# A change to a kernel

A Trainium2 kernel in raw Bass. Each change is traced through the code before it is run; then its result is given, and at the end why.

## The inputs

From the reference program:

~~~python
kernel_name = 'mk_gps_d1_gnn_r32_d2af82'
~~~

The reference program's inputs, by name, type and shape:

~~~text
x: float32 [3125, 256]
src: int32 [53125]
dst: int32 [53125]
L0_gnn_W: float32 [256, 256]
L0_gnn_att_src: float32 [4, 64]
L0_gnn_att_dst: float32 [4, 64]
L0_gnn_bias: float32 [256]
L0_mix_W_qkv: float32 [256, 384]
L0_mix_W_out: float32 [128, 256]
L0_mix_b_out: float32 [256]
L0_ffn_Wg: float32 [256, 8]
L0_ffn_bg: float32 [8]
L0_ffn_W1: float32 [8, 256, 1024]
L0_ffn_b1: float32 [8, 1024]
L0_ffn_W2: float32 [8, 1024, 256]
L0_ffn_b2: float32 [8, 256]
~~~

## The kernel

This version passes the check below. Parts that the changes do not touch are left out, as marked.

~~~python
from contextlib import ExitStack
import concourse.bass as bass
from concourse import mybir
F32 = mybir.dt.float32
I32 = mybir.dt.int32
U32 = mybir.dt.uint32
ALU = mybir.AluOpType
ACT = mybir.ActivationFunctionType
AX = mybir.AxisListType
P = 128
N = 3125
D = 256
NT = -(-N // P)
# ... lines 14 to 16 left out
HEADS = 4
C = D // HEADS
ROW = D + HEADS
HID = 128
DH = HID // HEADS
E = 53125
ET = -(-E // P)
EQ = ET // 4
NB = NT
# ... lines 26 to 36 stand in the diff
NCHOICE = 2 * NT
UT = (2 * N + NX * (P - 1)) // P
MINPAIRS = -(-2 * N // (2 * P))
# ... lines 40 to 50 stand in the diff
    return n + UNROLL
def from_one(n):
    return n + 1
class Chain:
    def __init__(self, sem):
        self.sem, self.n = sem, 0
# ... lines 57 to 59 left out
def graph_layer(nc, x, src, dst, w_gat, att_src, att_dst, gat_bias, w_qkv, w_out, b_out,
                w_gate, b_gate, w1, b1, w2, b2, out):
    h_table = nc.dram_tensor("h_table", (NPAD, ROW), F32, kind="Internal").ap()
    visit_tile = nc.dram_tensor("visit_tile", (P * VCOL,), I32, kind="Internal").ap()
    visit_block = nc.dram_tensor("visit_block", (P * VCOL,), I32, kind="Internal").ap()
    xn_table = nc.dram_tensor("xn_table", (NPAD, D), F32, kind="Internal").ap()
    with ExitStack() as whole:
        def sem(name):
            return whole.enter_context(nc.semaphore(name))
        def sb(scope, name, shape, dtype=F32):
            return scope.enter_context(nc.sbuf_tensor(name, shape, dtype))
        bank = [whole.enter_context(nc.psum_tensor(f"bank{k}", [P, 512], F32)) for k in range(8)]
        ident = sb(whole, "ident", [P, P])
        ones = sb(whole, "ones", [P, P])
        xs = sb(whole, "xs", [P, NT, D])
        acc = sb(whole, "acc", [P, NB + 1, ROW])
        stats = sb(whole, "stats", [P, NT, 6])
        moments = sb(whole, "moments", [P, NT, 2])
        rstd = sb(whole, "rstd", [P, NT])
# ... lines 79 to 86 stand in the diff
        xnT = sb(whole, "xnT", [P, NT, D])
        w_mix = sb(whole, "w_mix", [P, KD, D])
        weights_in = sem("weights_in")
        bias_in = sem("bias_in")
        self_ready = sem("self_ready")
        waited = sem("waited")
        with ExitStack() as early:
            hs = sb(early, "hs", [P, NT, D + 2 * HEADS])
# ... lines 95 to 101 left out
            with ExitStack() as scope:
# ... lines 103 to 107 left out
                edge_i = sb(scope, "edge_i", [EQ, 2, 4 * P], I32)
                edge_f = sb(scope, "edge_f", [EQ, 2, 4 * P])
                block_lo = sb(scope, "block_lo", [P, NB])
                tile_id = sb(scope, "tile_id", [P, 4])
                has = sb(scope, "has", [EQ, 4, NB])
                has2 = sb(scope, "has2", [EQ, 4, NB])
# ... lines 114 to 119 stand in the diff
                visit_id = sb(scope, "visit_id", [P, VCOL])
                past = sb(scope, "past", [P, VCOL, NB])
                within = sb(scope, "within", [P, VCOL, NB])
                from_visit = sb(scope, "from_visit", [P, NB + 1])
                change = sb(scope, "change", [P, NB])
                vb = sb(scope, "vb", [P, VCOL])
                vt = sb(scope, "vt", [P, VCOL])
                vb_i = sb(scope, "vb_i", [P, VCOL], I32)
                vt_i = sb(scope, "vt_i", [P, VCOL], I32)
                chunk_sum = sb(scope, "chunk_sum", [1, 1])
                chunk_lo = sb(scope, "chunk_lo", [1, MAXCHUNK])
# ... lines 131 to 141 left out
                consts = sem("consts")
# ... lines 143 to 161 left out
                PAIRS = ((3, 4), (5, 6), (2, 7), (3, 4), (5, 6))
# ... lines 163 to 178 left out
                with nc.Block() as block:
                    @block.sync
                    def _(sp):
# ... lines 182 to 193 left out
                        with sp.Fori(0, NT) as t:
                            sp.wait_ge(h_copied, ahead(t + 1))
                            sp.dma_start(h_table.rearrange("(t p) r -> p t r", p=P)[:, bass.ds(t, 1), :],
                                         hs[:, bass.ds(t, 1), 0:ROW]).then_inc(h_stored, 16)
                        sp.wait_ge(visits_ready, 2)
                        sp.dma_start(visit_tile.rearrange("(p c) -> p c", c=VCOL), vt_i[:, :]).then_inc(visits_stored, 16)
                        sp.dma_start(visit_block.rearrange("(p c) -> p c", c=VCOL), vb_i[:, :]).then_inc(visits_stored, 16)
# ... lines 201 to 203 left out
                    def _(pool):
# ... lines 205 to 211 left out
                        pool.affine_select(out=ident[:, :], in_=ident[:, :], compare_op=ALU.not_equal, fill=1.0,
                                           base=0, pattern=[[-1, P]], channel_multiplier=1).then_inc(consts, 1)
                        pool.memset(ones[:, :], 1.0).then_inc(consts, 1)
                        pool.memset(eps_col[:, :], EPS).then_inc(consts, 1)
                        pool.iota(iota_row[:, :], [[1, P]], base=0, channel_multiplier=0,
                                  allow_small_or_imprecise_dtypes=True).then_inc(consts, 1)
# ... lines 218 to 230 stand in the diff
                        pool.affine_select(out=upto[:, :], in_=upto[:, :], compare_op=ALU.is_ge, fill=0.0,
                                           base=0, pattern=[[1, P]], channel_multiplier=-1).then_inc(visit_consts, 1)
                        pool.memset(from_visit[:, NB:NB + 1], 0.0).then_inc(visit_consts, 1)
                        pool.wait_ge(bias_in, 48)
                        for i in range(NR):
                            pool.wait_ge(xn_ready, (i + 1) * UNROLL)
                            some = xs[:, i * UNROLL:(i + 1) * UNROLL, :]
                            pool.tensor_tensor(some, some, b_o[:, :].unsqueeze(1).broadcast_to((P, UNROLL, D)),
                                               ALU.add).then_inc(x_biased, 1)
                        pool.wait_ge(x_biased, NR)
                    @block.scalar
                    def _(act):
# ... lines 243 to 250 left out
                        act.wait_ge(consts, CONSTS)
# ... lines 252 to 254 left out
                        def keep(t, k):
                            act.wait_ge(turned, ahead(t + 1))
                            rows_T = bank[k % 2][:, 0:D]
                            act.activation(xnT_slot[:, k, :], rows_T, ACT.Copy).then_inc(xnT_ready, 1)
                            act.activation(flat(xnT[:, bass.ds(t, 1), :]), rows_T, ACT.Copy).then_inc(xnT_kept, 1)
                        def step(i, k, last):
# ... lines 261 to 264 left out
                            act.activation(flat(kv[:, bass.ds(t, 1), 0:2 * HID]), bank[PAIRS[k][1]][:, 0:2 * HID],
                                           ACT.Copy).then_inc(kv_copied, 1)
# ... lines 267 to 272 left out
                    def _(pe):
                        pe.wait_ge(consts, CONSTS)
# ... lines 275 to 287 left out
                        def step(i, k, last):
# ... lines 289 to 297 left out
                            for c in range(KD):
                                mm = pe.matmul(bank[PAIRS[k][1]][:, 0:2 * HID], xnT_slot[:, k, c * P:(c + 1) * P],
                                               w_kv[:, c, :], start=(c == 0), stop=(c == KD - 1))
                            mm.then_inc(projected, 1)
                        def before(i):
                            if i == 3:
# ... lines 304 to 306 left out
                                pe.transpose(bank[2][0:NB, P:P + EQ], last_q[:, :], ident[0:EQ, 0:EQ]).then_inc(spans_turned, 1)
# ... lines 308 to 316 left out
                    def _(dve):
                        def statistics(i, k):
                            dve.bn_stats(stats[:, k, :], flat(xs[:, bass.ds(i * UNROLL + k, 1), :])).then_inc(stats_ready, 1)
# ... lines 320 to 330 left out
                        def normalise(t, k):
                            dve.wait_ge(turned, ahead(t + 1 - UNROLL))
                            dve.tensor_scalar(xn[:, k, :], flat(xs[:, bass.ds(t, 1), :]), moments[:, k, 0:1],
                                              rstd[:, k:k + 1], ALU.subtract, ALU.mult).then_inc(xn_ready, 1)
# ... lines 335 to 338 left out
                        dve.wait_ge(edges_in, 64)
                        for j in range(2):
                            dve.tensor_copy(edge_f[:, j, :], edge_i[:, j, :]).then_inc(edges_f, 1)
                        dve.wait_ge(edges_f, 2)
                        by_tile = edge_f[:, 1, :].rearrange("q (k e) -> q k e", e=P)
                        dve.tensor_reduce(tile_min[:, :], by_tile, AX.X, ALU.min).then_inc(edges_done, 1)
# ... lines 345 to 351 stand in the diff
                        normalise(1, 1)
                        dve.wait_ge(weights_in, 80)
                        for j in range(2):
                            if j:
                                dve.wait_ge(v1.sem, v1.n)
                            v1.done(dve.tensor_tensor(att_w[:, :, :], w_h[:, :, 0:D],
                                                      att[:, j:j + 1, :].broadcast_to((P, KD, D)), ALU.mult))
# ... lines 359 to 365 left out
                        def step(i, k, last):
# ... lines 367 to 377 left out
                            dve.tensor_copy(flat(hs[:, bass.ds(t, 1), :]), bank[PAIRS[k][0]][:, 0:D + 2 * HEADS]).then_inc(h_copied, 1)
                        upto_b, of_b, first_b = rows[:, 0:NB], rows[:, NB:2 * NB], rows[:, 2 * NB:3 * NB]
                        grid = (P, VCOL, NB)
                        ids = visit_id[:, :].unsqueeze(2).broadcast_to(grid)
                        def after(instruction):
                            v1.done(instruction)
                            dve.wait_ge(v1.sem, v1.n)
                        def before(i):
                            if i == 1:
# ... lines 387 to 394 left out
                                after(dve.tensor_tensor(has2[:, :, :], has[:, :, :], tile_id[0:EQ, :].unsqueeze(2).broadcast_to(wide), ALU.mult))
                                dve.tensor_reduce(last_q[:, :], has2[:, :, :].rearrange("q k b -> q b k"), AX.X, ALU.max)
                                after(dve.tensor_scalar(has[:, :, :], has[:, :, :], -BIG, BIG - 1.0, ALU.mult, ALU.add))
                                after(dve.tensor_tensor(has2[:, :, :], has[:, :, :], tile_id[0:EQ, :].unsqueeze(2).broadcast_to(wide), ALU.add))
                                dve.tensor_reduce(first_q[:, :], has2[:, :, :].rearrange("q k b -> q b k"), AX.X, ALU.min).then_inc(spans_ready, 1)
                            if i == 3:
                                dve.wait_ge(spans_turned, 1)
# ... lines 402 to 408 stand in the diff
                            if i == 4:
                                dve.wait_ge(rows_spread, 1)
                                after(dve.tensor_copy(rows[:, :], bank[2][:, 0:3 * NB]))
                                after(dve.tensor_scalar(chunk_lo[:, :], chunk_lo[:, :], rows[0:1, NB - 1:NB], None, ALU.is_lt))
# ... lines 413 to 419 stand in the diff
                                after(dve.tensor_tensor(past[:, :, :], ids, upto_b.unsqueeze(1).broadcast_to(grid), ALU.is_ge))
                            if k == 1:
                                dve.tensor_reduce(vb[:, :], past[:, :, :], AX.X, ALU.add)
                            if k == 2:
                                after(dve.tensor_tensor(within[:, :, :], past[:, :, :], change[:, :].unsqueeze(1).broadcast_to(grid), ALU.mult))
# ... lines 425 to 431 stand in the diff
                                dve.tensor_copy(vb_i[:, :], vb[:, :]).then_inc(visits_ready, 1)
                        rounds(dve, step, before, after_last)
                        dve.wait_ge(h_copied, ahead(NT))
            with ExitStack() as scope:
                kmax = sb(scope, "kmax", [P, HID])
# ... lines 437 to 474 left out
                with nc.Block() as block:
                    @block.gpsimd
                    def _(pool):
# ... lines 478 to 485 left out
                        pool.tensor_tensor(acc[:, 0:NB, 0:D].rearrange("p t (h c) -> p t h c", c=C),
                                           hs[:, :, 0:D].rearrange("p t (h c) -> p t h c", c=C),
                                           acc[:, 0:NB, D:ROW].unsqueeze(3).broadcast_to((P, NB, HEADS, C)), ALU.mult).then_inc(self_ready, 1)
                    @block.vector
                    def _(dve):
                        def after(instruction):
                            v2.done(instruction)
                            dve.wait_ge(v2.sem, v2.n)
                        dve.tensor_reduce(amax_p[:, :], hs[:, :, D:D + HEADS].rearrange("p t h -> p h t"), AX.X, ALU.max).then_inc(amax_ready, 1)
# ... lines 495 to 498 left out
                        dve.tensor_scalar(amax_d[:, :], ident[0:HEADS, 0:HEADS], amax_c[:, 0:1], None, ALU.mult).then_inc(amax_diag, 1)
                        dve.wait_ge(kmax_turned, 1)
                        after(dve.tensor_reduce(kcol[:, :], bank[0][:, 0:P], AX.X, ALU.max))
                        dve.tensor_scalar(kdiag[:, :], ident[:, :], kcol[:, 0:1], None, ALU.mult).then_inc(kdiag_ready, 1)
# ... lines 503 to 512 left out
                        dve.tensor_tensor(self_z[:, :, :], self_z[:, :, :], shift, ALU.subtract).then_inc(self_logits, 1)
                        dve.wait_ge(kmax_spread, 1)
                        for i in range(NR):
                            keys = kv[:, i * UNROLL:(i + 1) * UNROLL, 0:HID]
                            dve.tensor_tensor(keys, keys, bank[2][:, 0:HID].unsqueeze(1).broadcast_to((P, UNROLL, HID)),
                                              ALU.subtract).then_inc(keys_shifted, 1)
# ... lines 519 to 522 left out
                        dve.tensor_tensor(ctx[:, :], ctx[:, :], head_mask[:, :], ALU.mult).then_inc(ctx_ready, 1)
# ... lines 524 to 533 left out
                    def _(act):
                        act.wait_ge(self_logits, 1)
                        act.activation(acc[:, 0:NB, D:ROW], self_z[:, :, :], ACT.Exp).then_inc(self_exp, 1)
                        for i in range(NR):
                            keys = kv[:, i * UNROLL:(i + 1) * UNROLL, 0:HID]
                            act.wait_ge(keys_shifted, i + 1)
                            act.activation(keys, keys, ACT.Exp).then_inc(keys_exp, 1)
                    @block.tensor
                    def _(pe):
                        pe.wait_ge(amax_ready, 1)
                        pe.transpose(bank[1][0:HEADS, 0:P], amax_p[:, :], ident[:, :]).then_inc(amax_turned, 1)
# ... lines 545 to 547 left out
                        pe.matmul(bank[3][:, 0:HEADS], ones[0:HEADS, :], amax_d[:, :], start=True, stop=True).then_inc(amax_spread, 1)
# ... lines 549 to 553 left out
                        for t in range(NT):
# ... lines 555 to 557 left out
                            mm = pe.matmul(bank[0][:, 0:HID + 1], kv[0:n, t, 0:HID], kv[0:n, t, HID:2 * HID + 1],
                                           start=(t == 0), stop=(t == NT - 1))
                        mm.then_inc(ctx_summed, 1)
# ... lines 561 to 565 left out
                        pe.wait_ge(ctx_out_ready, 1)
                        pe.wait_ge(w_qT_ready, 1)
                        for c in range(KD):
                            mm = pe.matmul(bank[3][:, c * D:(c + 1) * D], w_qT[:, c * P:(c + 1) * P], ctx_out[:, :],
                                           start=True, stop=True)
                        mm.then_inc(w_mix_summed, 1)
# ... lines 572 to 585 stand in the diff
            hot_ready = sem("hot_ready")
            hot_turned = sem("hot_turned")
            hotT_ready = sem("hotT_ready")
            ad_ready = sem("ad_ready")
            logit_step = sem("logit_step")
            logits_ready = sem("logits_ready")
            exp_ready = sem("exp_ready")
            weighted = sem("weighted")
            summed = sem("summed")
            added = sem("added")
            def steps(eng, c, step):
                for r in range(RING):
                    step(c * NGRP + r, r, r, RING)
                with eng.Fori(1, NGRP // RING - 1) as i:
                    for r in range(RING):
                        step(c * NGRP + i * RING + r, i * RING + r, r, RING)
                for r in range(RING):
                    step(c * NGRP + NGRP - RING + r, NGRP - RING + r, r, RING - 1 - r)
            with nc.Block() as block:
                @block.sync
# ... lines 606 to 619 stand in the diff
                def _(pool):
                    for counts in (summed, added, logits_ready):
                        pool.sem_inc(counts, 1)
                    chunks = pool.value_load(chunks_i[0:1, 0:1], min_val=1, max_val=MAXCHUNK)
                    with pool.Fori(0, chunks) as c:
                        with pool.Fori(0, NGRP // RING) as i:
                            for r in range(RING):
                                pool.wait_ge(cols_ready, c * NGRP + i * RING + r + 1)
                                pool.sem_inc(waited, 1)
                                for j in range(G):
                                    pool.indirect_dma_start(gathered[:, r, j, :], None, h_table,
                                                            bass.IndirectOffsetOnAxis(ap=index[:, r, j:j + 1], axis=0)
                                                            ).then_inc(gather_done[r], 16)
# ... lines 633 to 649 stand in the diff
                        act.wait_ge(hot_turned, n)
                        act.activation(one_hotT[:, half, :, :].rearrange("p a b -> p (a b)"), turned_bank[half][:, :],
# ... lines 652 to 657 stand in the diff
                            act.wait_ge(ad_ready, from_one(n + 1))
                            turned_out(n + 3, r % 2)
                        if ahead >= LEAD:
                            free = n + LEAD - RING + 1 if not isinstance(s, int) or s >= RING else n - r + max(r + LEAD - RING + 1, 0)
                            columns(s + LEAD, (r + LEAD) % RING, free)
                        if ahead >= 1:
                            exps(n + 2, (r + 1) % RING)
                    with act.Fori(0, chunks) as c:
                        act.wait_ge(table_in, c * 32 + 32)
                        act.sem_inc(waited, 1)
                        for r in range(LEAD):
                            columns(r, r, c * NGRP)
                        turned_out(c * NGRP + 1, 0)
                        turned_out(c * NGRP + 2, 1)
                        exps(c * NGRP + 1, 0)
                        steps(act, c, step)
# ... lines 674 to 680 stand in the diff
                        for j in range(G):
                            tr = pe.transpose(turned_bank[half][:, j * P:(j + 1) * P], one_hot[:, r, j, :], ident[:, :])
                        tr.then_inc(hot_turned, 1)
# ... lines 684 to 728 stand in the diff
                            dve.wait_ge(ad_ready, from_one(n + 1))
                            dve.tensor_tensor(z[:, :, :], gathered[:, r, :, D:ROW], ad[:, :, 0:HEADS], ALU.add).then_inc(logit_step, 1)
                        elif part == 1:
                            dve.wait_ge(logit_step, n * 2 + 1)
                            dve.scalar_tensor_tensor(out=z[:, :, :], in0=z[:, :, :], scalar=SLOPE, in1=z[:, :, :],
                                                     op0=ALU.mult, op1=ALU.max).then_inc(logit_step, 1)
                        else:
# ... lines 736 to 788 stand in the diff
        tile_expert = sb(whole, "tile_expert", [P, UT], I32)
        slot_token = sb(whole, "slot_token", [P, UT])
        slot_read = sb(whole, "slot_read", [P, UT])
        slot_share = sb(whole, "slot_share", [P, UT])
        with ExitStack() as scope:
            w_g = sb(scope, "w_g", [P, KD, NX])
# ... lines 795 to 873 left out
            with nc.Block() as block:
# ... lines 875 to 894 left out
                def _(pool):
# ... lines 896 to 908 left out
                    pool.affine_select(out=before_row[:, :], in_=before_row[:, :], compare_op=ALU.is_ge, fill=0.0,
                                       base=-1, pattern=[[1, P]], channel_multiplier=-1).then_inc(pool3, 1)
                    pool.wait_ge(den_ready, 1)
                    pool.wait_ge(bias_in, 48)
                    for i in range(NR):
                        tiles = slice(i * UNROLL, (i + 1) * UNROLL)
                        sums = acc[:, tiles, 0:D].rearrange("p t (h c) -> p t h c", c=C)
                        pool.tensor_tensor(sums, sums, rden[:, tiles, :].unsqueeze(3).broadcast_to((P, UNROLL, HEADS, C)),
                                           ALU.mult).then_inc(gat_scaled, 1)
                        pool.wait_ge(gat_scaled, i + 1)
                        sums = acc[:, tiles, 0:D]
                        pool.tensor_tensor(sums, sums, gat_bias_sb[:, :].unsqueeze(1).broadcast_to((P, UNROLL, D)),
                                           ALU.add).then_inc(gat_ready, 1)
                    for m in range(NCHOICE // UNROLL):
# ... lines 923 to 927 left out
                        pool.tensor_tensor(what[m % 2][:, :, 1, :], in_tile[m % 2],
                                           share[:, m * UNROLL // NT, nodes].unsqueeze(2).broadcast_to(grid), ALU.mult).then_inc(what_ready, 1)
                @block.scalar
                def _(act):
                    def slots(i):
                        for k in range(UNROLL):
                            act.wait_ge(mixed, ahead(i * UNROLL + k + 1 - UNROLL))
                            act.activation(mix_slot[:, k, :], flat(xnT[:, bass.ds(i * UNROLL + k, 1), :]),
                                           ACT.Copy).then_inc(slot_ready, 1)
                    def finish(i):
# ... lines 938 to 941 left out
                        for b in range(TURN_BANKS):
                            act.wait_ge(turned2, i * TURN_BANKS + b + 1)
                            width = min(2, UNROLL - 2 * b) * D
                            act.activation(flat(xnT_slot[:, :, :])[:, 2 * b * D:2 * b * D + width], bank[b][:, 0:width],
                                           ACT.Copy).then_inc(xn2T_ready, 1)
# ... lines 947 to 953 left out
                    act.activation(ratio[:, :], ratio[:, :], ACT.Exp).then_inc(exp2_ready, 1)
                @block.tensor
                def _(pe):
                    def mix(i):
                        for k in range(UNROLL):
                            t = i * UNROLL + k
                            pe.wait_ge(slot_ready, t + 1)
                            pe.wait_ge(mix_added, from_one(i * UNROLL if k < 4 else t - 3))
                            for c in range(KD):
                                mm = pe.matmul(bank[3 + k % 4][:, 0:D], mix_slot[:, k, c * P:(c + 1) * P], w_mix[:, c, :],
                                               start=(c == 0), stop=(c == KD - 1))
                            mm.then_inc(mixed, 1)
                    def gates(i):
# ... lines 967 to 973 left out
                        for k in range(UNROLL):
                            if k % 2 == 0:
                                pe.wait_ge(xn2T_ready, i * TURN_BANKS + k // 2 + 1)
                            logits = bank[7][:, bass.ds((i * UNROLL + k) * NX, NX)]
                            for c in range(KD):
                                mm = pe.matmul(logits, xnT_slot[:, k, c * P:(c + 1) * P], w_g[:, c, :],
                                               start=(c == 0), stop=(c == KD - 1))
                            mm.then_inc(gated, 1)
# ... lines 982 to 1001 left out
                def _(dve):
                    def after(instruction):
                        v3.done(instruction)
                        dve.wait_ge(v3.sem, v3.n)
                    dve.reciprocal(rden[:, :, :], acc[:, 0:NB, D:ROW]).then_inc(den_ready, 1)
                    def add_mix(i):
                        for k in range(UNROLL):
# ... lines 1009 to 1011 left out
                            dve.tensor_tensor(row, row, bank[3 + k % 4][:, 0:D], ALU.add).then_inc(mix_added, 1)
                    def moments_of(i):
                        dve.wait_ge(gat_ready, i + 1)
                        dve.wait_ge(mix_added, from_one(i * UNROLL + UNROLL))
                        some = xs[:, bass.ds(i * UNROLL, UNROLL), :]
                        dve.scalar_tensor_tensor(out=some, in0=acc[:, bass.ds(i * UNROLL, UNROLL), 0:D], scalar=0.0, in1=some,
                                                 op0=ALU.max, op1=ALU.add).then_inc(x_step, 1)
                        dve.wait_ge(x_step, i + 1)
                        dve.sem_inc(waited, 1)
                        for k in range(UNROLL):
                            dve.bn_stats(stats[:, k, :], flat(xs[:, bass.ds(i * UNROLL + k, 1), :])).then_inc(stats2_ready, 1)
# ... lines 1023 to 1029 left out
                    def normalise(i):
# ... lines 1031 to 1036 left out
                        for k in range(UNROLL):
                            dve.tensor_scalar(xn[:, k, :], flat(xs[:, bass.ds(i * UNROLL + k, 1), :]), moments[:, k, 0:1],
                                              rstd[:, k:k + 1], ALU.subtract, ALU.mult).then_inc(xn2_ready, 1)
# ... lines 1040 to 1058 left out
                    dve.tensor_tensor(ratio[:, :], top[:, :, 1], top[:, :, 0], ALU.subtract).then_inc(ratio_ready, 1)
# ... lines 1060 to 1067 left out
                    dve.tensor_scalar(both, both, valid[:, 0:1], None, ALU.mult).then_inc(choice_ready, 1)
# ... lines 1069 to 1099 left out
                    for m in range(NCHOICE // UNROLL):
# ... lines 1101 to 1104 left out
                        dve.tensor_tensor(in_tile[m % 2], tile_no[:, :].unsqueeze(1).broadcast_to(grid),
                                          slot_at[:, 1, some].unsqueeze(2).broadcast_to(grid), ALU.is_equal).then_inc(tiles_found, 1)
                        dve.tensor_tensor(place[m % 2], iota_row[:, :].unsqueeze(1).broadcast_to((P, UNROLL, P)),
                                          slot_at[:, 0, some].unsqueeze(2).broadcast_to((P, UNROLL, P)), ALU.is_equal).then_inc(places_ready, 1)
# ... lines 1109 to 1123 left out
        with ExitStack() as scope:
# ... lines 1125 to 1156 left out
            with nc.Block() as block:
                @block.sync
                def _(sp):
                    def load(u, k):
                        e = sp.value_load(tile_expert[0:1, bass.ds(u, 1)], min_val=0, max_val=NX - 1)
                        return w1[bass.ds(e, 1), :, :].rearrange("a (k p) f -> p (a k) f", p=P)
                    for u in range(2):
                        sp.dma_start(w1_slot[:, u, :, :], load(u, u)).then_inc(w1_in[u], 16)
# ... lines 1165 to 1171 left out
                def _(pool):
                    def read(u, k):
                        pool.wait_ge(read_ready, u + 1)
                        pool.sem_inc(waited, 1)
                        pool.indirect_dma_start(xg[:, k, :], None, xn_table,
                                                bass.IndirectOffsetOnAxis(ap=read_index[:, k:k + 1], axis=0)).then_inc(xg_in[k], 16)
                    def step(u, k, ahead):
# ... lines 1179 to 1185 left out
                        pool.indirect_dma_start(out, bass.IndirectOffsetOnAxis(ap=add_index[:, k:k + 1], axis=0),
                                                y[:, k, :], None, compute_op=ALU.add).then_inc(y_added, 16)
# ... lines 1188 to 1193 left out
                def _(act):
                    def turned_in(u, k):
                        act.wait_ge(xg_turned, u + 1)
                        act.activation(xgT[:, k, :], bank[0][:, 0:D], ACT.Copy).then_inc(xgT_ready, 1)
                    def gelu(u, k):
                        act.wait_ge(b1_ready, u + 1)
                        for half in range(2):
                            act.wait_ge(hidden_summed, 2 * u + half + 1)
# ... lines 1202 to 1216 left out
                def _(pe):
# ... lines 1218 to 1225 left out
                    def widen(u, k):
                        pe.wait_ge(xgT_ready, u + 1)
                        pe.wait_ge(w1_in[k], uses(u, k) * 16)
                        for f in range(KF):
                            for c in range(KD):
                                mm = pe.matmul(bank[1 + 2 * k + f // 4][:, f % 4 * P:(f % 4 + 1) * P],
                                               w1_slot[:, k, c, f * P:(f + 1) * P], xgT[:, k, c * P:(c + 1) * P],
                                               start=(c == 0), stop=(c == KD - 1))
                            if f % 4 == 3:
                                mm.then_inc(hidden_summed, 1)
                    def step(u, k, ahead):
# ... lines 1237 to 1241 left out
                        for f in range(KF):
# ... lines 1243 to 1246 left out
                            mm = pe.matmul(bank[5 + k][:, 0:D], hiddenT[:, k, f * P:(f + 1) * P],
                                           flat(w2_sb[:, bass.ds(e * KF + f, 1), :]), start=(f == 0), stop=(f == KF - 1))
                        mm.then_inc(y_summed, 1)
# ... lines 1250 to 1254 left out
                def _(dve):
                    def index(u, k):
                        if not isinstance(u, int) or u >= 2:
                            dve.wait_ge(xg_turned, u - 1)
                        dve.tensor_copy(read_index[:, k:k + 1], slot_read[:, bass.ds(u, 1)]).then_inc(read_ready, 1)
# ... lines 1260 to 1298 left out
~~~

## The check

Each version is built for the chip and then run in the instruction-level simulator with its race detector on. The run must end, and the outputs must be finite and agree with the reference within bounds. A version can fail by a data race, a semaphore race, a deadlock, NaN or inf, wrong values, a read of memory that it has not written, or a refusal by the build. The simulator fills memory that was never written with NaN and refuses most reads of bytes that still belong to an earlier tile.

## Change 1, to the kernel above

~~~diff
--- before.py
+++ after.py
@@ -26,11 +26,13 @@
 BIG = 16384.0
 CH = 448
 G = 4
+GP = G // 2
 RING = 8
 LEAD = 4
 NGRP = CH // G
-MAXCHUNK = -(-(ET * NB) // CH)
-VCOL = 84
+CP = CH // 2
+MAXCHUNK = -(-(ET // 2 * NB) // CP)
+VCOL = 42
 NX = 8
 FF = 1024
 KF = FF // P
@@ -40,11 +42,11 @@
 SPARE = P
 UNROLL = 5
 NR = NT // UNROLL
-CONSTS = 6
+CONSTS = 8
 EPS = 1e-5
 SLOPE = 0.2
 QSCALE = float(DH) ** -0.5
-assert UT % 2 == 0 and ET % 4 == 0 and NT % UNROLL == 0 and P * VCOL >= MAXCHUNK * CH and NGRP % RING == 0 and EQ <= P
+assert UT % 2 == 0 and ET % 4 == 0 and NT % UNROLL == 0 and P * VCOL >= MAXCHUNK * CP and ET % 2 == 0 and NGRP % RING == 0 and EQ <= P
 def flat(ap):
     return ap.rearrange("p a b -> p (a b)")
 def ahead(n):
@@ -79,8 +81,8 @@
         gat_bias_sb = sb(whole, "gat_bias_sb", [P, D])
         iota_row = sb(whole, "iota_row", [P, P])
         adc = sb(whole, "adc", [P, NB + 1, 2 * HEADS])
-        src_col = sb(whole, "src_col", [P, ET])
-        dst_col = sb(whole, "dst_col", [P, ET])
+        src_col = sb(whole, "src_col", [P, ET + 1])
+        dst_col = sb(whole, "dst_col", [P, ET + 1])
         minus_base = sb(whole, "minus_base", [P, NB + 1])
         chunks_i = sb(whole, "chunks_i", [1, 1], I32)
         eps_col = sb(whole, "eps_col", [P, 1])
@@ -114,6 +116,7 @@
                 first_q = sb(scope, "first_q", [EQ, NB])
                 last_q = sb(scope, "last_q", [EQ, NB])
                 span = sb(scope, "span", [NB, 4])
+                span_i = sb(scope, "span_i", [NB, 1], I32)
                 upto = sb(scope, "upto", [P, P])
                 span_rows = sb(scope, "span_rows", [NB, 3 * NB])
                 rows = sb(scope, "rows", [P, 3 * NB])
@@ -218,13 +221,15 @@
                         pool.iota(minus_base[:, :], [[-P, NB + 1]], base=0, channel_multiplier=0,
                                   allow_small_or_imprecise_dtypes=True).then_inc(consts, 1)
                         pool.memset(kv[:, :, 2 * HID:2 * HID + 1], 1.0).then_inc(consts, 1)
+                        pool.memset(src_col[:, ET:ET + 1], 0.0).then_inc(consts, 1)
+                        pool.memset(dst_col[:, ET:ET + 1], 4095.0).then_inc(consts, 1)
                         pool.iota(block_lo[:, :], [[P, NB]], base=0, channel_multiplier=0,
                                   allow_small_or_imprecise_dtypes=True).then_inc(visit_consts, 1)
                         pool.iota(tile_id[:, :], [[1, 4]], base=0, channel_multiplier=4,
                                   allow_small_or_imprecise_dtypes=True).then_inc(visit_consts, 1)
                         pool.iota(visit_id[:, :], [[1, VCOL]], base=0, channel_multiplier=VCOL,
                                   allow_small_or_imprecise_dtypes=True).then_inc(visit_consts, 1)
-                        pool.iota(chunk_lo[:, :], [[CH, MAXCHUNK]], base=0, channel_multiplier=0,
+                        pool.iota(chunk_lo[:, :], [[CP, MAXCHUNK]], base=0, channel_multiplier=0,
                                   allow_small_or_imprecise_dtypes=True).then_inc(visit_consts, 1)
                         g1.done(pool.memset(upto[:, :], 1.0))
                         pool.wait_ge(g1.sem, g1.n)
@@ -345,7 +350,7 @@
                         dve.tensor_reduce(tile_max[:, :], by_tile, AX.X, ALU.max).then_inc(edges_done, 1)
                         for j, column in ((0, src_col), (1, dst_col)):
                             dve.wait_ge(edges_turned, j + 1)
-                            dve.tensor_copy(column[:, :].rearrange("p (q k) -> p k q", k=4),
+                            dve.tensor_copy(column[:, 0:ET].rearrange("p (q k) -> p k q", k=4),
                                             bank[j][:, 0:4 * EQ].rearrange("p (k q) -> p k q", k=4)).then_inc(edges_done, 1)
                         invert(0)
                         normalise(0, 0)
@@ -402,7 +407,9 @@
                                 after(dve.tensor_reduce(span[:, 0:1], bank[2][0:NB, 0:EQ], AX.X, ALU.min))
                                 after(dve.tensor_reduce(span[:, 1:2], bank[2][0:NB, P:P + EQ], AX.X, ALU.max))
                                 after(dve.tensor_tensor(span[:, 2:3], span[:, 1:2], span[:, 0:1], ALU.subtract))
-                                after(dve.tensor_scalar(span[:, 3:4], span[:, 2:3], 0.0, None, ALU.max))
+                                after(dve.tensor_scalar(span_i[:, :], span[:, 2:3], 0.0, 1.0, ALU.max, ALU.add))
+                                after(dve.tensor_scalar(span_i[:, :], span_i[:, :], 1, None, ALU.arith_shift_right))
+                                after(dve.tensor_copy(span[:, 3:4], span_i[:, :]))
                                 dve.tensor_scalar(span_rows[:, 0:NB], upto[0:NB, 0:NB], span[:, 3:4], None, ALU.mult)
                                 dve.tensor_scalar(span_rows[:, NB:2 * NB], ident[0:NB, 0:NB], span[:, 3:4], None, ALU.mult)
                                 dve.tensor_scalar(span_rows[:, 2 * NB:3 * NB], ident[0:NB, 0:NB], span[:, 0:1], None, ALU.mult).then_inc(rows_ready, 1)
@@ -413,7 +420,8 @@
                                 after(dve.tensor_reduce(chunk_sum[:, :], chunk_lo[:, :], AX.X, ALU.add))
                                 after(dve.tensor_copy(chunks_i[:, :], chunk_sum[:, :]))
                                 after(dve.tensor_tensor(of_b, upto_b, of_b, ALU.subtract))
-                                after(dve.tensor_tensor(from_visit[:, 0:NB], first_b, of_b, ALU.subtract))
+                                after(dve.scalar_tensor_tensor(out=from_visit[:, 0:NB], in0=of_b, scalar=-2.0, in1=first_b,
+                                                               op0=ALU.mult, op1=ALU.add))
                                 after(dve.tensor_tensor(change[:, :], from_visit[:, 1:NB + 1], from_visit[:, 0:NB], ALU.subtract))
                         def after_last(k):
                             if k == 0:
@@ -425,7 +433,8 @@
                             if k == 3:
                                 after(dve.tensor_reduce(vt[:, :], within[:, :, :], AX.X, ALU.add))
                             if k == 4:
-                                after(dve.tensor_tensor(vt[:, :], vt[:, :], visit_id[:, :], ALU.add))
+                                after(dve.scalar_tensor_tensor(out=vt[:, :], in0=visit_id[:, :], scalar=2.0, in1=vt[:, :],
+                                                               op0=ALU.mult, op1=ALU.add))
                                 after(dve.tensor_scalar(vt[:, :], vt[:, :], from_visit[:, 0:1], None, ALU.add))
                                 after(dve.tensor_scalar(vt[:, :], vt[:, :], float(ET - 1), None, ALU.min))
                                 dve.tensor_copy(vt_i[:, :], vt[:, :]).then_inc(visits_ready, 1)
@@ -572,14 +581,17 @@
         w2_in = sem("w2_in")
         w2_sb = sb(whole, "w2_sb", [P, NX * KF, D])
         with ExitStack() as scope:
-            table = sb(scope, "table", [1, 2, CH], I32)
+            table = sb(scope, "table", [1, 2, CP], I32)
             gathered = sb(scope, "gathered", [P, RING, G, ROW])
             index = sb(scope, "index", [P, RING, G], U32)
-            local = sb(scope, "local", [P, RING, G])
             one_hot = sb(scope, "one_hot", [P, RING, G, P])
             one_hotT = sb(scope, "one_hotT", [P, 2, G, P])
             z = sb(scope, "z", [P, G, HEADS])
             turned_bank, ad_bank, sum_bank = bank[0:2], bank[2:4], bank[4:8]
+            def alpha(half):
+                return ad_bank[half][:, 128:128 + G * HEADS].rearrange("p (j h) -> p j h", j=G)
+            def local(r):
+                return ad_bank[r % 2][:, 256 + r // 2 * G:256 + (r // 2 + 1) * G]
             table_in = sem("table_in")
             cols_ready = sem("cols_ready")
             gather_done = [sem(f"gather_done{r}") for r in range(RING)]
@@ -606,14 +618,14 @@
                 def _(sp):
                     chunks = sp.value_load(chunks_i[0:1, 0:1], min_val=1, max_val=MAXCHUNK)
                     with sp.Fori(0, chunks) as c:
-                        first = sp.snap(c * CH)
+                        first = sp.snap(c * CP)
                         sp.wait_ge(added, from_one(first))
                         sp.sem_inc(waited, 1)
-                        sp.dma_start(table[0:1, 0, :], visit_tile[bass.ds(first, CH)].unsqueeze(0)).then_inc(table_in, 16)
-                        sp.dma_start(table[0:1, 1, :], visit_block[bass.ds(first, CH)].unsqueeze(0)).then_inc(table_in, 16)
+                        sp.dma_start(table[0:1, 0, :], visit_tile[bass.ds(first, CP)].unsqueeze(0)).then_inc(table_in, 16)
+                        sp.dma_start(table[0:1, 1, :], visit_block[bass.ds(first, CP)].unsqueeze(0)).then_inc(table_in, 16)
                         with sp.If(c == 0):
                             for e in range(NX):
-                                sp.wait_ge(added, from_one(2 * G * (e + 1)))
+                                sp.wait_ge(added, from_one(2 * GP * (e + 1)))
                                 sp.dma_start(w2_sb[:, e * KF:(e + 1) * KF, :],
                                              w2[e:e + 1, :, :].rearrange("e (k p) d -> p (e k) d", p=P)).then_inc(w2_in, 16)
                 @block.gpsimd
@@ -633,17 +645,17 @@
                 @block.scalar
                 def _(act):
                     chunks = act.value_load(chunks_i[0:1, 0:1], min_val=1, max_val=MAXCHUNK)
-                    tile_regs = [act.alloc_register(f"act_tile{j}") for j in range(G)]
-                    block_regs = [act.alloc_register(f"act_block{j}") for j in range(G)]
+                    tile_regs = [act.alloc_register(f"act_tile{j}") for j in range(GP)]
+                    block_regs = [act.alloc_register(f"act_block{j}") for j in range(GP)]
                     def columns(s, r, free):
-                        act.load(tile_regs, table[0:1, 0, bass.ds(s * G, G)])
-                        act.load(block_regs, table[0:1, 1, bass.ds(s * G, G)])
+                        act.load(tile_regs, table[0:1, 0, bass.ds(s * GP, GP)])
+                        act.load(block_regs, table[0:1, 1, bass.ds(s * GP, GP)])
                         act.wait_ge(summed, from_one(free))
-                        for j in range(G):
+                        for j in range(GP):
                             t = act.snap(tile_regs[j], min_val=0, max_val=ET - 1)
                             b = act.snap(block_regs[j], min_val=0, max_val=NB)
-                            act.activation(index[:, r, j:j + 1], src_col[:, bass.ds(t, 1)], ACT.Copy)
-                            op = act.activation(local[:, r, j:j + 1], dst_col[:, bass.ds(t, 1)], ACT.Identity,
+                            act.activation(index[:, r, 2 * j:2 * j + 2], src_col[:, bass.ds(t, 2)], ACT.Copy)
+                            op = act.activation(local(r)[:, 2 * j:2 * j + 2], dst_col[:, bass.ds(t, 2)], ACT.Identity,
                                                 bias=minus_base[:, bass.ds(b, 1)])
                         op.then_inc(cols_ready, 1)
                     def turned_out(n, half):
@@ -652,6 +664,7 @@
                                        ACT.Copy).then_inc(hotT_ready, 1)
                     def exps(n, r):
                         act.wait_ge(logits_ready, from_one(n))
+                        act.activation(alpha(r % 2), z[:, :, :], ACT.Exp).then_inc(exp_ready, 1)
                         act.activation(gathered[:, r, :, D:ROW], z[:, :, :], ACT.Exp).then_inc(exp_ready, 1)
                     def step(n, s, r, ahead):
                         if ahead >= 2:
@@ -674,7 +687,7 @@
                 @block.tensor
                 def _(pe):
                     chunks = pe.value_load(chunks_i[0:1, 0:1], min_val=1, max_val=MAXCHUNK)
-                    block_regs = [pe.alloc_register(f"pe_block{j}") for j in range(G)]
+                    block_regs = [pe.alloc_register(f"pe_block{j}") for j in range(GP)]
                     pe.sem_inc(ad_ready, 1)
                     def turn(n, r, half):
                         pe.wait_ge(hot_ready, n)
@@ -684,45 +697,49 @@
                     def spread(n, half):
                         pe.wait_ge(hotT_ready, n)
                         for j in range(G):
-                            b = pe.snap(block_regs[j], min_val=0, max_val=NB)
+                            b = pe.snap(block_regs[j // 2], min_val=0, max_val=NB)
                             mm = pe.matmul(ad_bank[half][:, j * 2 * HEADS:(j + 1) * 2 * HEADS], one_hotT[:, half, j, :],
                                            flat(adc[:, bass.ds(b, 1), :]), start=True, stop=True)
                         mm.then_inc(ad_ready, 1)
                     def step(n, s, r, ahead):
                         if ahead >= 2:
-                            pe.load(block_regs, table[0:1, 1, bass.ds((s + 2) * G, G)])
+                            pe.load(block_regs, table[0:1, 1, bass.ds((s + 2) * GP, GP)])
                             pe.wait_ge(logits_ready, from_one(n + 1))
                             spread(n + 3, r % 2)
                         pe.wait_ge(weighted, n + 1)
-                        for j in range(G):
-                            pe.wait_ge(added, from_one((n - 1) * G + j + 1 if not isinstance(s, int) or s > 0 else n * G))
-                            mm = pe.matmul(sum_bank[j][:, 0:ROW], one_hot[:, r, j, :], gathered[:, r, j, :],
-                                           start=True, stop=True)
+                        pe.wait_ge(added, from_one((n - 1) * GP if not isinstance(s, int) or s > 1 else (n - s) * GP))
+                        for p in range(GP):
+                            for j in (2 * p, 2 * p + 1):
+                                mm = pe.matmul(sum_bank[r % 2 * GP + p][:, 0:ROW], one_hot[:, r, j, :], gathered[:, r, j, :],
+                                               start=(j % 2 == 0), stop=(j % 2 == 1))
                         mm.then_inc(summed, 1)
                         if ahead >= 3:
                             turn(n + 4, (r + 3) % RING, (r + 1) % 2)
                     with pe.Fori(0, chunks) as c:
                         pe.wait_ge(table_in, c * 32 + 32)
                         pe.sem_inc(waited, 1)
-                        pe.load(block_regs, table[0:1, 1, 0:G])
+                        pe.load(block_regs, table[0:1, 1, 0:GP])
                         turn(c * NGRP + 1, 0, 0)
                         spread(c * NGRP + 1, 0)
                         turn(c * NGRP + 2, 1, 1)
-                        pe.load(block_regs, table[0:1, 1, G:2 * G])
+                        pe.load(block_regs, table[0:1, 1, GP:2 * GP])
                         spread(c * NGRP + 2, 1)
                         turn(c * NGRP + 3, 2, 0)
                         steps(pe, c, step)
                 @block.vector
                 def _(dve):
                     chunks = dve.value_load(chunks_i[0:1, 0:1], min_val=1, max_val=MAXCHUNK)
-                    block_regs = [dve.alloc_register(f"dve_block{j}") for j in range(G)]
-                    def hot(r, j):
-                        return dve.tensor_scalar(one_hot[:, r, j, :], iota_row[:, :], local[:, r, j:j + 1], None, ALU.is_equal)
-                    def add_sum(n, j):
-                        b = dve.snap(block_regs[j], min_val=0, max_val=NB)
-                        dve.wait_ge(added, from_one(n * G + j))
+                    block_regs = [dve.alloc_register(f"dve_block{j}") for j in range(GP)]
+                    def hot(r):
+                        return dve.tensor_tensor(one_hot[:, r, :, :], iota_row[:, :].unsqueeze(1).broadcast_to((P, G, P)),
+                                                 local(r).unsqueeze(2).broadcast_to((P, G, P)), ALU.is_equal)
+                    def add_sum(n, r, p):
+                        b = dve.snap(block_regs[p], min_val=0, max_val=NB)
+                        if p == 0:
+                            dve.wait_ge(summed, from_one(n + 1))
+                        dve.wait_ge(added, from_one(n * GP + p))
                         dve.tensor_tensor(flat(acc[:, bass.ds(b, 1), :]), flat(acc[:, bass.ds(b, 1), :]),
-                                          sum_bank[j][:, 0:ROW], ALU.add).then_inc(added, 1)
+                                          sum_bank[r % 2 * GP + p][:, 0:ROW], ALU.add).then_inc(added, 1)
                     def logits(n, r, half, part):
                         ad = ad_bank[half][:, 0:G * 2 * HEADS].rearrange("p (j a) -> p j a", j=G)
                         if part == 0:
@@ -736,53 +753,45 @@
                             dve.wait_ge(logit_step, n * 2 + 2)
                             dve.tensor_tensor(z[:, :, :], z[:, :, :], ad[:, :, HEADS:2 * HEADS], ALU.subtract).then_inc(logits_ready, 1)
                     def weigh(n, r):
-                        dve.wait_ge(exp_ready, n + 1)
+                        dve.wait_ge(exp_ready, n * 2 + 2)
                         message = gathered[:, r, :, 0:D].rearrange("p j (h c) -> p j h c", c=C)
-                        dve.tensor_tensor(message, message,
-                                          gathered[:, r, :, D:ROW].unsqueeze(3).broadcast_to((P, G, HEADS, C)),
+                        dve.tensor_tensor(message, message, alpha(r % 2).unsqueeze(3).broadcast_to((P, G, HEADS, C)),
                                           ALU.mult).then_inc(weighted, 1)
                     with dve.Fori(0, chunks) as c:
                         rounds = c * (NGRP // RING)
                         def step(n, s, r, ahead):
                             before = not isinstance(s, int) or s > 0
                             if before:
-                                dve.load(block_regs, table[0:1, 1, bass.ds(s * G - G, G)])
+                                dve.load(block_regs, table[0:1, 1, bass.ds(s * GP - GP, GP)])
                             weigh(n, r)
+                            if before:
+                                add_sum(n - 1, r + 1, 0)
+                            if ahead >= 1:
+                                dve.wait_ge(gather_done[(r + 1) % RING], ring_count(n, s, r))
+                                logits(n + 1, (r + 1) % RING, (r + 1) % 2, 0)
                             if ahead >= 3:
                                 dve.wait_ge(cols_ready, n + 4)
+                                hot((r + 3) % RING).then_inc(hot_ready, 1)
+                            if ahead >= 1:
+                                logits(n + 1, (r + 1) % RING, (r + 1) % 2, 1)
                             if before:
-                                dve.wait_ge(summed, from_one(n))
-                            for j in range(G):
-                                if before:
-                                    add_sum(n - 1, j)
-                                if j == 2 and ahead >= 1:
-                                    logits(n + 1, (r + 1) % RING, (r + 1) % 2, 2)
-                                if ahead >= 3:
-                                    op = hot((r + 3) % RING, j)
-                                if j == 0 and ahead >= 1:
-                                    dve.wait_ge(gather_done[(r + 1) % RING], ring_count(n, s, r))
-                                    logits(n + 1, (r + 1) % RING, (r + 1) % 2, 0)
-                                if j == 1 and ahead >= 1:
-                                    logits(n + 1, (r + 1) % RING, (r + 1) % 2, 1)
-                            if ahead >= 3:
-                                op.then_inc(hot_ready, 1)
+                                add_sum(n - 1, r + 1, 1)
+                            if ahead >= 1:
+                                logits(n + 1, (r + 1) % RING, (r + 1) % 2, 2)
                         def ring_count(n, s, r):
                             uses = (n + 1 - (r + 1) % RING)
                             return uses * (16 * G // RING) + 16 * G
                         dve.wait_ge(table_in, c * 32 + 32)
                         for r in range(3):
                             dve.wait_ge(cols_ready, c * NGRP + r + 1)
-                            for j in range(G):
-                                op = hot(r, j)
-                            op.then_inc(hot_ready, 1)
+                            hot(r).then_inc(hot_ready, 1)
                         dve.wait_ge(gather_done[0], rounds * 16 * G + 16 * G)
                         for part in range(3):
                             logits(c * NGRP, 0, 0, part)
                         steps(dve, c, step)
-                        dve.load(block_regs, table[0:1, 1, CH - G:CH])
-                        dve.wait_ge(summed, from_one(c * NGRP + NGRP))
-                        for j in range(G):
-                            add_sum(c * NGRP + NGRP - 1, j)
+                        dve.load(block_regs, table[0:1, 1, CP - GP:CP])
+                        for p in range(GP):
+                            add_sum(c * NGRP + NGRP - 1, NGRP - 1, p)
         b1_cols = sb(whole, "b1_cols", [P, NX * KF])
         b2_sb = sb(whole, "b2_sb", [P, NX, D])
         middle_pairs = sb(whole, "middle_pairs", [1, 1], I32)
~~~

### Trace

1. The diff, hunk by hunk.
   - Constants: `GP = 2`, `CP = 224`, `MAXCHUNK` and `VCOL = 42`. A visit becomes a pair of adjacent edge tiles.
   - `CONSTS` becomes 8 and the assert changes.
   - `src_col`, `dst_col` gain one column; new `span_i`.
   - Pool: two memsets on `consts`; the `chunk_lo` step becomes `CP`.
   - DVE set-up: copy into `column[:, 0:ET]`; pair count through `span_i`; `from_visit` and `vt` with factor 2.
   - Edge phase: `table` is halved; SBUF `local` is removed; `alpha(half)` and `local(r)` now live in `ad_bank`, which is banks 2 and 3.
   - SP: offsets and `added` counts use `CP` and `GP`.
   - ACT: `columns` writes two columns per visit; `exps` has two activations, each incrementing `exp_ready`.
   - PE: pair registers, two accumulating matmuls per sum bank, and a new `added` wait.
   - DVE: one wide `hot`, `add_sum` per pair, `weigh` reading `alpha`, and a reordered `step`.

2. Sizes. `ET` = 416, `NB` = 25, `NGRP` = 112. `MAXCHUNK` = ceil(208·25/224) = 24, and 24·224 = 5376 = 128·42, so the assert holds with equality. `t` is at most 415, so `bass.ds(t, 2)` ends at column 416, the new last one. The pool memsets columns `ET:ET + 1` to 0 and 4095. The printed consts increments are ident, ones, eps, iota, minus_base, kv and the two new ones: 8. Bounds and count agree.

3. Does the pair arithmetic lose or repeat tiles? The pair count is (max(span,0)+1)>>1, so a span of 5 gives 3 pairs. `of_b` becomes the exclusive start by `upto_b - of_b`, and `from_visit = first - 2·of_b`, so `vt = first + 2·(visit - start)`. For an odd span the extra tile lies past the block's last tile; its destinations match no one-hot row. The sentinel gives at least 4095-3200 = 895, also no match. The integer shift uses an int32 tile and an int immediate; the Trainium skill says shifts act on raw bits, so it gives the intended integer if the builder encodes 1 as an integer. The values hold.

4. Sum banks. Group n uses `sum_bank[r % 2 * GP + p]`. In each bank j even has `start` and j odd has `stop`, back to back, so no other group opens there. PE waits `added` for `from_one((n - 1) * GP)`, meaning groups through n-2 are added; group n-2 was the last user of that half. For s = 0 and 1 it waits `(n - s) * GP`, all of the previous chunk. For n = 5, `added` must be 9 = 1 + 4·2. DVE reads `r + 1` for group n-1, the same parity, after `summed` reaches n+1 in that call. Closed.

5. Could the removed `summed` wait expose `one_hot`? `hot((r + 3) % RING)` overwrites group n-5's slot. It waits `cols_ready` n+4, and ACT issued those columns only after `summed` covered group n-5. Closed transitively. `local` slots are equally safe by bytes: at step n the slot of group n-4 is reused after `from_one(n - 3)`.

6. `exp_ready` gives two per group, and `weigh` waits `n * 2 + 2`. So both `alpha` and `gathered[..., D:ROW]` are written before the message is scaled, and `z` is free for the next logits. `alpha` for group n+1 overwrites group n-1's; `weigh(n-1)` precedes the `logits_ready` that ACT waits for. Closed by bytes.

7. New operands. ACT writes fp32 to PSUM at 4-byte addresses, which is legal. `hot` has one SBUF and one PSUM tensor input, as has `weigh`. No GpSimd instruction touches the new PSUM views, since `index` stays in SBUF. Every `start=True` of `spread` clears written bits across the bank but not data, so `local` and `alpha` bytes survive. Legal.

8. Now bank order rather than byte order. Columns 0:32 of `ad_bank[h]` are written by PE, 128:144 by ACT, 256:272 by ACT. The Trainium skill's PSUM page says any two different engines touching one bank and quadrant at once collide, even at disjoint columns, reads included. What orders PE's `spread` against ACT's `columns`?

   Take middle step n = 16, r = 0. ACT runs `turned_out(19, 0)`, whose activation increments `hotT_ready` to 19, then `columns(s + 4, 4, 13)`. That writes `local(4)`, in `ad_bank[0]`, once `summed` is at least `from_one(13)` = 14. PE at step 16 waits `logits_ready` >= 18 and, in `spread(19, 0)`, `hotT_ready` >= 19, then writes `ad_bank[0]`. The 19th `hotT_ready` precedes the ACT column writes; no later ACT increment is awaited by this PE write. In the other direction, ACT waits for `ad_ready` >= 18 and `hot_turned` >= 19, which cover the spreads of groups 0..17, while this spread is group 18. Nothing orders the two writes to bank 2.

9. Does another wait close it? `cols_ready` for these columns is awaited by pool and DVE, and PE sees it only through waits later than this spread, such as that on `hot_ready`. The `weighted` wait comes after `spread` in PE's step. It stays open.

10. DVE `weigh(16)` reads `alpha(0)` in bank 2 after `exp_ready` >= 34, which ACT gives at the end of step 15. PE's `spread(19, 0)` waits for `logits_ready` 18, not `weighted` 17, so this read is also unordered with the PE write. ACT's `columns` at step 16 overlaps it in bank 2 too: `summed` >= 14 concerns group 12. These are three engines in one bank with no edges between them.

11. First trips show the same: at n = 0, PE `spread(3, 0)` writes bank 2 while ACT `columns(4, 4, ...)` writes `local(4)` in bank 2 and DVE `weigh(0)` reads `alpha(0)`. The last trips with `ahead` below 2 drop `spread`. The old kernel kept `local` and the exponentials in SBUF, so `ad_bank` was shared only by PE and DVE, with `ad_ready` and `logits_ready` between them.

12. Weighing. Space shrinks; counts, indices and the accumulation agree; no cycle was found in the new waits. The standing fault is the unordered access to banks 2 and 3 by PE, ACT and DVE from the first group. The bytes are disjoint, so it fails only if the detector judges PSUM by bank, which the check's wording includes. Forecast: a data race as a PSUM bank conflict.

Verdict before the run: it fails with a data race (chance of passing: 27 in 100).

### Result

The version failed with a data race.

~~~text
PsumBankConflict: PSUM bank conflict (core 0): Activation WRITE(bank2) and the earlier DVE READ(bank2) both use PSUM bank 2, partitions 0-31, and nothing orders them: the earlier instruction is DVE instruction #177 and engine Activation is only synchronized with DVE instructions through #176.
Prior Instruction I-4052 : DVE TensorTensor wait:S[cols_ready]>=R[DVE_tmp_4049] out=[dt.float32@one_hot_set:[[4096, 128], [1, 512]]] in=[dt.float32@iota_row_set:[[128, 128], [0, 4], [1, 128]], dt.float32@bank2_set+256:[[512, 128], [1, 4], [0, 128]]] op=AluOpType.is_equal  update:S[hot_ready]++1
Current Instruction I-1467 : ACT Activation out=[dt.float32@bank2_set+260:[[512, 128], [1, 2]]] in=[dt.float32@dst_col_set:R[Activation_tmp_1461][[417, 128], [1, 2]], dt.float32@minus_base_set:R[Activation_tmp_1465][[26, 128], [1, 1]], 1, 0] func=ActivationFunctionType.Identity 
~~~

## Trying a fix

Steps 8 to 11 found it. Here the pair is prologue work: `hot(0)` reads `bank2_set+256`, `local(0)`, while `columns(2, 2, ...)` writes `bank2_set+260`, `local(2)`. Separate banks are needed, and all eight are taken; the halved `table` leaves SBUF for both `local` and `alpha`.

~~~diff
--- before.py
+++ after.py
@@ -588,9 +588,11 @@
             one_hotT = sb(scope, "one_hotT", [P, 2, G, P])
             z = sb(scope, "z", [P, G, HEADS])
+            alpha_sb = sb(scope, "alpha_sb", [P, 2, G, HEADS])
+            local_sb = sb(scope, "local_sb", [P, RING, G])
             turned_bank, ad_bank, sum_bank = bank[0:2], bank[2:4], bank[4:8]
             def alpha(half):
-                return ad_bank[half][:, 128:128 + G * HEADS].rearrange("p (j h) -> p j h", j=G)
+                return alpha_sb[:, half, :, :]
             def local(r):
-                return ad_bank[r % 2][:, 256 + r // 2 * G:256 + (r // 2 + 1) * G]
+                return local_sb[:, r, :]
             table_in = sem("table_in")
             cols_ready = sem("cols_ready")
~~~

Banks 2 and 3 return to PE and DVE alone, ordered by `ad_ready` and `logits_ready`. For `local` and `alpha` here, in SBUF only byte order matters, and steps 5 and 6 showed it for both. The two tiles take 256 bytes per partition against 1792 freed by `table`. What remains is a fault the stop hid, in the pair arithmetic or the shorter waits on `added`; both recount correctly, so a pass is likely. Chance of passing: 86 in 100.

The patched version passed the check.

The patched version passed; it was not run on a chip. The patch cures the fault: ACT's writes leave banks 2 and 3. It gives up the PSUM placement of `local` and `alpha`. "Steps 8 to 11 found it" is too wide: none pairs ACT with a `hot` read. "Separate banks are needed" is false: SBUF served. "Prologue work" is likely, not stated by the message. The `alpha` hunk was not run alone.

## Why change 1 failed

The deciding rule, from the message and the Trainium skill's PSUM page: two engines may not use one bank and quadrant together, even at different columns.

Before the change `local` was an SBUF tensor, so this overlap was harmless. A run on a chip would go wrong if the two overlap in time: that page measured VectorE reads colliding with ScalarE writes, raising an error, with the reads mostly wrong, while a write that collided only with a read landed intact.

The trace in hindsight. Step 8 decided it: `local` in `ad_bank` makes ACT's column writes share a bank with other engines without an edge. It paired them with PE's `spread`, and step 10 with `weigh`; the reported partner, DVE's `hot` read, was not named. Step 5 cleared `local` by bytes and did not return to `hot` by bank. Its premise of a removed `summed` wait is false: the wait moved into `add_sum`, whose call with `p == 0` still precedes `hot` in every step that had the wait before.

Step 12's aside that the check's wording includes judging PSUM by bank is unsupported: the check lists a data race and does not mention banks. Recounted: 13, 14, 18, 19 and 34 agree with the code.

Step 10's second fault, `weigh(16)` against `spread(19, 0)`, follows from the code, but its separate failure was not run. The patched version lacks it, because `alpha` is in SBUF. The PE and ACT pair of step 8 was likewise not run alone, and is gone with `local` in SBUF. Step 3 left the shift immediate's encoding to the builder; the patched version keeps those lines.

To carry over. When a small buffer moves from SBUF into spare columns of a PSUM bank, check every access to it, run-ahead writes and reads alike, against every other engine's access to that bank and quadrant, other slots included; where nothing orders the two, disjoint columns do not help.
